# A change to a kernel

A Trainium2 kernel in Tile. Each change is traced through the code before it is run; then its result is given, and at the end why.

## The inputs

The reference program's inputs, by name, type and shape:

~~~text
x: float32 [4, 1024, 512]
cond_1024: float32 [4, 512]
mask_BxS_bf1: bool [4, 1024]
L0_cond_torus_dist: float32 [1, 1024, 1024]
L0_cond_ln1_g: float32 [512]
L0_cond_ln1_b: float32 [512]
L0_cond_Wqkv: float32 [512, 1536]
L0_cond_Wout: float32 [512, 512]
L0_cond_torus_scale: float32 [16]
L0_cond_ln2_g: float32 [512]
L0_cond_ln2_b: float32 [512]
L0_cond_W1: float32 [512, 2048]
L0_cond_b1: float32 [2048]
L0_cond_W2: float32 [2048, 512]
L0_cond_b2: float32 [512]
L0_cond_Wt: float32 [512, 1024]
L0_cond_bt: float32 [1024]
L1_cond_g1: float32 [512]
L1_cond_w_ada1: float32 [1024, 512]
L1_cond_b_ada1: float32 [1024]
L1_cond_w_qkv: float32 [1536, 512]
L1_cond_b_qkv: float32 [1536]
L1_cond_w_proj: float32 [512, 512]
L1_cond_b_proj: float32 [512]
L1_cond_g2: float32 [512]
L1_cond_w_ada2: float32 [1024, 512]
L1_cond_b_ada2: float32 [1024]
L1_cond_w_fc1: float32 [2048, 512]
L1_cond_b_fc1: float32 [2048]
L1_cond_w_fc2: float32 [512, 2048]
L1_cond_b_fc2: float32 [512]
~~~

## The kernel

This version passes the check below. Parts that the changes do not touch are left out, as marked.

~~~python
from contextlib import ExitStack
import concourse.bass as bass
import concourse.tile as tile
from concourse import mybir
from concourse._compat import with_exitstack
from concourse.masks import make_identity
F32 = mybir.dt.float32
BF16 = mybir.dt.bfloat16
U8 = mybir.dt.uint8
AF = mybir.ActivationFunctionType
ALU = mybir.AluOpType
AX = mybir.AxisListType
PSUM = bass.MemoryType.PSUM
DRAM = bass.MemoryType.DRAM
P = 128
B, L, D, H, F = 4, 1024, 512, 16, 2048
HD = D // H
KT = D // P
FT = F // P
LT = L // P
NT = B * LT
NHG = D // P
HPG = H // NHG
QC = 256
NQ = QC // P
EPS = 1e-5
# ... lines 27 to 29 left out
MAGIC = 12582912.0
SCALE = float(HD) ** -0.5
ALL = {
    mybir.EngineType.PE, mybir.EngineType.DVE, mybir.EngineType.Activation, mybir.EngineType.Pool
}
@with_exitstack
def two_blocks(ctx: ExitStack, tc: tile.TileContext, a: dict, out: bass.AP):
    nc = tc.nc
    const = ctx.enter_context(tc.tile_pool(name="const", bufs=1))
    dram = ctx.enter_context(tc.tile_pool(name="dram", bufs=1, space=DRAM))
# ... lines 40 to 43 left out
    def row(pool, name, parts=P):
        v = a[name]
        t = pool.tile([parts, v.shape[0]], F32, name=f"row_{name}")
        nc.scalar.dma_start(t, v.partition_broadcast(parts))
        return t
    ident = const.tile([P, P], F32, name="ident")
    make_identity(nc, ident)
    identb = const.tile([P, P], BF16, name="identb")
    nc.vector.tensor_copy(identb, ident)
    ones = const.tile([P, P], F32, name="ones")
# ... lines 54 to 58 left out
    eps_rms = const.tile([P, 1], F32, name="eps_rms")
    nc.gpsimd.memset(eps_rms, RMS_EPS)
    g1c, b1c = column("L0_cond_ln1_g", KT), column("L0_cond_ln1_b", KT)
    g2c, b2c = column("L0_cond_ln2_g", KT), column("L0_cond_ln2_b", KT)
    btc = column("L0_cond_bt", 2 * KT)
    bf1c = column("L0_cond_b1", FT)
# ... lines 65 to 67 left out
    ada_rows = {
        n: [dram.tile([2, D], F32, name=f"ada{n}_{b}") for b in range(B)] for n in (1, 2)
    }
    squares = const.tile([P, NT], F32, name="squares")
    wf1 = dram.tile([P, KT, F], BF16, name="wf1_q")
    wf2 = dram.tile([P, FT, D], BF16, name="wf2_q")
    x1, x2, x3 = (
        [dram.tile([P, D], F32, name=f"x{n}_{t}") for t in range(NT)] for n in (1, 2, 3)
    )
    def copy(i, o, x):
        if i % 2:
            nc.vector.tensor_copy(o, x)
        else:
            nc.scalar.copy(o, x)
    def norm_stats(small, xs):
        n = len(xs)
        mv = small.tile([P, n, 2], F32, name="mv")
        for i, x in enumerate(xs):
            st = small.tile([P, 6], F32, name="bnst")
            nc.vector.bn_stats(st, x)
            nc.vector.bn_aggr(mv[:, i, :], st)
        rstd = small.tile([P, n], F32, name="rstd")
# ... lines 90 to 161 stand in the diff
        stats, prep, qkv, project = parts
        heads, sums, pt, es, lows, o_tiles, mask, accs = {}, {}, {}, {}, {}, {}, {}, {}
        def start(u, j):
            es[u, j] = begin(u[0], u[1], u[2] * NQ + u[3], j)
        def scores(u, c):
            b, hg, qc, qi = u
            qt = qc * NQ + qi
            if c == 0:
                if qi == 0:
                    sums[b, hg, qc] = small.tile([P, NQ, HPG], F32, name="sums")
                lows[u] = small.tile([P, HPG, 2], F32, name="low")
            qT, kT, _ = heads[b, hg]
            s = [ps_s.tile([P, 512], F32, name="scores", tag="s") for _ in range(HPG)]
            for j in range(HPG):
                rows = slice(j * HD, (j + 1) * HD)
                nc.tensor.matmul(
                    s[j], lhsT=qT[rows, bass.ts(qt, P)], rhs=kT[rows, bass.ts(c, 512)],
                    start=True, stop=mask[b] is None,
# ... lines 180 to 191 left out
        def turn(u, j, h2, engine):
            b, hg, qc, qi = u
            if qi == 0:
                pt[b, hg, qc, j, h2] = pts.tile([P, LT // 2, QC], F32, name="pt", tag=f"pt{h2}")
            tr = ps_mm.tile([P, LT // 2, P], F32, name="tr", tag="mm")
            for k in range(LT // 2):
                nc.tensor.transpose(
                    tr[:, k, :], es[u, j][:, bass.ts(h2 * (LT // 2) + k, P)], ident
                )
            engine(pt[b, hg, qc, j, h2][:, :, bass.ts(qi, P)], tr)
# ... lines 202 to 204 left out
                accs[pair] = ps_acc.tile([P, 2, QC], F32, name="acc", tag="acc")
# ... lines 206 to 243 left out
        nu = L // P
        SL = 8
        n_stats, n_prep, n_qkv, n_proj = pieces
        plan = {}
        def spread(gen, n, first, last):
            slots = [s for s in range(first, last) if s % SL > 5 or (s % 4 and s // SL % 2 == 0)]
            for p in range(n):
                plan.setdefault(slots[p * len(slots) // n], []).append((gen, 1))
            plan.setdefault(last - 1, []).append((gen, 1000))
        def in_turn(*gens):
            gens = list(gens)
            while gens:
                gen = gens.pop(0)
                for free in gen:
                    yield free
                    if free:
                        gens.append(gen)
                        break
        for b in range(B):
            first = b * NHG * nu
# ... lines 264 to 271 stand in the diff
                if b and hg == 1:
                    both = in_turn(project(b - 1, o_tiles), gen)
                    spread(both, n_proj + n_qkv, SL * (at + 2) + 2, SL * (at + nu))
                else:
                    spread(gen, n_qkv, SL * (at + 1), SL * (at + nu))
        end = len(units)
        spread(project(B - 1, o_tiles), n_proj, SL * (end + 2) + 2, SL * (end + nu))
        for gen in (stats(0), prep(0), qkv(0, 0, heads)):
            for _ in gen:
                pass
        mask[0] = masked(0)
        for j in range(HPG):
            start(units[0], j)
        ready = None
        with tc.manual_schedule(engines=ALL):
            for i in range(end + nu):
                now = units[i] if i < end else None
                old = units[i - 1] if 0 < i <= end else None
                pair = units[i - 3][:3] if i % 2 and 3 <= i < end + 3 else None
# ... lines 291 to 329 left out
        nc.scalar.activation(e, e, AF.Exp, bias=low, scale=-1.0, accum_out=total)
    with ExitStack() as st:
        wp = st.enter_context(tc.tile_pool(name="l0w", bufs=1))
        wqkv = wp.tile([P, KT, 3 * D], F32, name="wqkv")
        wout = wp.tile([P, KT, D], F32, name="wout")
        xp = st.enter_context(tc.tile_pool(name="l0x", bufs=5))
# ... lines 336 to 339 left out
        with tc.tile_pool(name="mod", bufs=1) as ap, tc.tile_pool(
# ... lines 341 to 370 left out
        tmp = st.enter_context(tc.tile_pool(name="l0t", bufs=2))
        hp = st.enter_context(tc.tile_pool(name="l0h", bufs=1))
        qkvp = st.enter_context(tc.tile_pool(name="l0qkv", bufs=2))
        dp = st.enter_context(tc.tile_pool(name="l0d", bufs=2))
        sp = st.enter_context(tc.tile_pool(name="l0s", bufs=9))
        pts = st.enter_context(tc.tile_pool(name="l0pt", bufs=6))
        op = st.enter_context(tc.tile_pool(name="l0o", bufs=LT))
        small = st.enter_context(tc.tile_pool(name="l0small", bufs=4))
        ps_s = st.enter_context(tc.tile_pool(name="l0ps_s", bufs=4, space=PSUM))
        ps_mm = st.enter_context(tc.tile_pool(name="l0ps_mm", bufs=3, space=PSUM))
        ps_acc = st.enter_context(tc.tile_pool(name="l0ps_acc", bufs=1, space=PSUM))
        hT, rows = {}, {}
# ... lines 383 to 388 left out
        def stats(b):
            mv = small.tile([P, LT, 2], F32, name="mv")
            for t in range(LT):
                st = small.tile([P, 6], F32, name="bnst")
                nc.vector.bn_stats(st, load_x(b, t))
                nc.vector.bn_aggr(mv[:, t, :], st)
                yield True
            rstd = small.tile([P, LT], F32, name="rstd")
            nc.scalar.activation(rstd, mv[:, :, 1], AF.Sqrt, bias=eps_ln)
            nc.vector.reciprocal(rstd, rstd)
            rows[b] = mv, rstd
            yield True
        def prep(b):
            mv, rstd = rows.pop(b)
            hT[b] = hp.tile([P, KT, L], F32, name="hT")
            xs = []
            for t in range(LT):
                x = load_x(b, t)
                nc.vector.tensor_scalar(
                    x, x, mv[:, t, 0:1], rstd[:, t : t + 1], ALU.subtract, ALU.mult
                )
                xs.append(x)
# ... lines 411 to 416 stand in the diff
                        nc.tensor.transpose(tr[:, i, :], xs[i][:, bass.ts(k, P)], ident)
                    nc.scalar.activation(
                        hT[b][:, k, bass.ts(t // 4, 512)],
                        tr.rearrange("p t q -> p (t q)"),
                        AF.Identity,
                        scale=mod_a[:, k, b : b + 1],
                        bias=mod_b[:, k, b : b + 1],
                    )
                    yield True
                xs = []
        def qkv(b, hg, heads):
            qT = qkvp.tile([P, L], F32, name="qT")
            kT = qkvp.tile([P, L], F32, name="kT")
            v = qkvp.tile([P, LT, P], F32, name="v")
            heads[b, hg] = qT, kT, v
            for half in range(2):
                for n, o in ((0, qT), (1, kT)):
                    mm = ps_mm.tile([P, 512], F32, name="qk_ps", tag="mm")
                    for k in range(KT):
                        nc.tensor.matmul(
                            mm,
                            lhsT=wqkv[:, k, bass.ds(n * D + hg * P, P)],
                            rhs=hT[b][:, k, bass.ts(half, 512)],
                            start=(k == 0),
                            stop=(k == KT - 1),
                        )
                        if k < KT - 1:
                            yield False
                    if n == 0:
                        nc.scalar.mul(o[:, bass.ts(half, 512)], mm, -SCALE)
                    else:
                        nc.vector.tensor_copy(o[:, bass.ts(half, 512)], mm)
                    yield True
                mm = ps_mm.tile([P, 4, P], F32, name="v_ps", tag="mm")
                for i in range(4):
                    for k in range(KT):
                        nc.tensor.matmul(
                            mm[:, i, :],
                            lhsT=hT[b][:, k, bass.ts(half * 4 + i, P)],
                            rhs=wqkv[:, k, bass.ds(2 * D + hg * P, P)],
                            start=(k == 0),
                            stop=(k == KT - 1),
                        )
                    if i < 3:
                        yield False
                nc.scalar.copy(v[:, half * 4 : half * 4 + 4, :], mm)
                yield True
# ... lines 464 to 482 left out
        def project(b, o_tiles):
# ... lines 484 to 491 left out
            oT = turned(0)
            yield True
            for t in range(LT):
                x = load_x(b, t)
                after = turned(t + 1) if t + 1 < LT else None
                yield True
                mm = ps_mm.tile([P, D], F32, name="out_ps", tag="mm")
                for k in range(KT):
                    nc.tensor.matmul(
                        mm, lhsT=oT[:, k, :], rhs=wout[:, k, :],
                        start=(k == 0), stop=(k == KT - 1),
                    )
                    if k == 1:
                        yield False
                nc.vector.tensor_tensor(x, mm, x, ALU.add)
                nc.sync.dma_start(x1[b * LT + t], x)
                oT = after
                yield True
# ... lines 510 to 667 stand in the diff
        nc.gpsimd.tensor_tensor(xn, xn, rows[:, 1, :], ALU.add)
        return xn
    def ada_load(pool, n, b):
        t = pool.tile([P, 2, D], F32, name="ada")
# ... lines 672 to 762 stand in the diff
            return sp.tile([P, L], F32, name="e")
        def half_l1(e, low, c, s):
            nc.vector.tensor_scalar(
                e[:, bass.ts(c, 512)], s, -SCALE, low[:, 0:1] if c else 3.0e38,
                ALU.mult, ALU.min, accum_out=low[:, c : c + 1],
            )
        def project(b, o_tiles):
            oqs, oqTs, deq, xs = {}, {}, {}, {}
# ... lines 771 to 780 stand in the diff
                    for k in range(KT):
                        nc.tensor.matmul(
                            mm, lhsT=oqTs[t - 3][:, k, :], rhs=wp1[:, k, :],
                            start=(k == 0), stop=(k == KT - 1),
                        )
                    x = xs[t - 3]
                    nc.vector.scalar_tensor_tensor(x, mm, deq[t - 3], x, ALU.mult, ALU.add)
                    nc.gpsimd.tensor_tensor(x, x, bp, ALU.add)
                    nc.sync.dma_start(x3[b * LT + t - 3], x)
                if 0 <= t - 4:
                    at = b * LT + t - 4
                    sq = tmp.tile([P, D], F32, name="sq", bufs=1)
                    nc.scalar.activation(
                        sq, xs.pop(t - 4), AF.Square, accum_out=squares[:, at : at + 1]
                    )
                yield True
# ... lines 797 to 803 stand in the diff
        w1 = wp.tile([P, KT, F], BF16, name="wf1")
        w2 = wp.tile([P, FT, D], BF16, name="wf2")
        b1r = row(wp, "L1_cond_b_fc1")
        b2r = row(wp, "L1_cond_b_fc2")
        magic = wp.tile([P, 1], F32, name="magic")
        nc.gpsimd.memset(magic, MAGIC)
        small = st.enter_context(tc.tile_pool(name="f1small", bufs=6))
        ps_h = st.enter_context(tc.tile_pool(name="f1ps_h", bufs=2, space=PSUM))
        ps_tr = st.enter_context(tc.tile_pool(name="f1ps_tr", bufs=2, space=PSUM))
        ps_o = st.enter_context(tc.tile_pool(name="f1ps_o", bufs=2, space=PSUM))
        adap = st.enter_context(tc.tile_pool(name="f1ada", bufs=2))
        tmp = st.enter_context(tc.tile_pool(name="f1t", bufs=3))
        xp = st.enter_context(tc.tile_pool(name="f1x", bufs=LT + 2))
        rows, xs, xns, xqs, xqTs, hs, hqs, hqTs, outs = {}, {}, {}, {}, {}, {}, {}, {}, {}
        HALF = F // 2
        rstd = wp.tile([P, NT], F32, name="rms_f")
        nc.scalar.activation(rstd, squares, AF.Sqrt, bias=eps_rms, scale=1.0 / D)
        nc.vector.reciprocal(rstd, rstd)
        for k in range(KT):
            nc.sync.dma_start(w1[:, k, :], wf1[:, k, :])
        def normed(t):
            if t % LT == 0:
                rows[t // LT] = ada_load(adap, 2, t // LT)
            xs[t] = xp.tile([P, D], F32, name="xr")
            nc.sync.dma_start(xs[t], x3[t])
            xns[t] = modulate(tmp, xs[t], rstd[:, t : t + 1], rows[t // LT])
        def quantised(t):
# ... lines 831 to 837 stand in the diff
            xqs[t] = xq, deq
        def turned(t):
            xq, deq = xqs.pop(t)
            tr = ps_tr.tile([P, KT, P], BF16, name="tr_x", tag="tr")
            for k in range(KT):
                nc.tensor.transpose(tr[:, k, :], xq[:, bass.ts(k, P)], identb)
            xqT = tmp.tile([P, KT, P], BF16, name="xqT")
            nc.scalar.copy(xqT, tr)
            xqTs[t] = xqT, deq
        def hidden(t, half):
            xqT, deq = xqTs[t]
            if half == 0:
                hs[t] = tmp.tile([P, F], F32, name="h")
            mm = ps_h.tile([P, 2, 512], F32, name="h_ps")
            for c in range(2):
                for k in range(KT):
                    nc.tensor.matmul(
                        mm[:, c, :], lhsT=xqT[:, k, :],
                        rhs=w1[:, k, bass.ts(half * 2 + c, 512)],
                        start=(k == 0), stop=(k == KT - 1),
                    )
            h = hs[t][:, bass.ts(half, HALF)]
            nc.vector.scalar_tensor_tensor(
                h, mm.rearrange("p c n -> p (c n)"), deq, b1r[:, bass.ts(half, HALF)],
                ALU.mult, ALU.add,
            )
            nc.scalar.activation(h, h, AF.Gelu)
        def hidden_quantised(t):
# ... lines 866 to 872 stand in the diff
            hqs[t] = hq, deq
        def hidden_turned(t):
            hq, deq = hqs.pop(t)
            hqT = tmp.tile([P, FT, P], BF16, name="hqT")
            for half in range(2):
                tr = ps_tr.tile([P, FT // 2, P], BF16, name="tr_h", tag="tr")
                for k in range(FT // 2):
                    nc.tensor.transpose(
                        tr[:, k, :], hq[:, bass.ts(half * (FT // 2) + k, P)], identb
                    )
                nc.scalar.copy(hqT[:, bass.ts(half, FT // 2), :], tr)
            hqTs[t] = hqT, deq
        def second(t):
            hqT, deq = hqTs.pop(t)
            mm = ps_o.tile([P, D], F32, name="o_ps", tag="o")
            for k in range(FT):
                nc.tensor.matmul(
                    mm, lhsT=hqT[:, k, :], rhs=w2[:, k, :],
                    start=(k == 0), stop=(k == FT - 1),
                )
            outs[t] = mm, deq
# ... lines 894 to 899 left out
        with tc.manual_schedule(engines=ALL):
# ... lines 901 to 953 left out
~~~

## The check

Each version is built for the chip and then run in the instruction-level simulator with its race detector on. The run must end, and the outputs must be finite and agree with the reference within bounds. A version can fail by a data race, a semaphore race, a deadlock, NaN or inf, wrong values, a read of memory that it has not written, or a refusal by the build. The simulator fills memory that was never written with NaN and refuses most reads of bytes that still belong to an earlier tile. Tile gives a tile its slot at its first write; tiles of one tag take their slots in the order in which the code first writes them, while other ready work may be reordered; a deadlock over slots is found when the kernel is built.

## Change 1, to the kernel above

~~~diff
--- before.py
+++ after.py
@@ -90,72 +90,58 @@
         nc.scalar.activation(rstd, mv[:, :, 1], AF.Sqrt, bias=eps_ln)
         nc.vector.reciprocal(rstd, rstd)
         return mv, rstd
-    def quantise(small, src, dst, wmean, keep=1):
-        n = src.shape[0]
-        am = small.tile([n, 1], F32, name="am")
+    def quantise(small, src, dst, wmean, deq):
+        am = small.tile([src.shape[0], 1], F32, name="am")
         nc.vector.tensor_reduce(am, src, AX.X, ALU.max, apply_absolute_value=True)
-        s, deq = factors(small, am, wmean, keep)
+        s = factors(small, am, wmean, deq)
         nc.vector.tensor_scalar(src, src, s, MAGIC, ALU.mult, ALU.add)
         nc.gpsimd.tensor_scalar(dst, src, 1.0, -MAGIC, ALU.mult, ALU.add)
-        return deq
-    def factors(small, am, wmean, keep=1):
+    def factors(small, am, wmean, deq):
         n = am.shape[0]
         nc.vector.tensor_scalar(am, am, EPS, 1.0 / 127.0, ALU.max, ALU.mult)
         s = small.tile([n, 1], F32, name="qs")
         nc.vector.reciprocal(s, am)
-        deq = small.tile([n, 1], F32, name="deq", tag=f"deq_x{keep}", bufs=keep * small.bufs)
         nc.vector.tensor_scalar_mul(deq, am, wmean[:n])
-        return s, deq
-    def ternary(stage, small, psum, name, dsts):
-        src = a[name].rearrange("(t p) n -> p t n", p=P)
-        kt, n = src.shape[1], src.shape[2]
-        w = stage.tile([P, kt, n], F32, name="wstage", tag="wstage")
-        part = small.tile([P, kt], F32, name=f"part_{name}")
-        for t in range(kt):
-            nc.sync.dma_start(w[:, t, :], src[:, t, :])
-        for t in range(kt):
-            nc.vector.tensor_reduce(
-                part[:, t : t + 1], w[:, t, :], AX.X, ALU.add, apply_absolute_value=True
-            )
-        tot = psum.tile([P, kt], F32, name="mm", tag="mm")
-        nc.tensor.matmul(tot, lhsT=ones, rhs=part, start=True, stop=True)
-        mean = const.tile([P, 1], F32, name=f"mean_{name}")
-        nc.vector.tensor_reduce(mean, tot, AX.X, ALU.add)
-        nc.vector.tensor_scalar(mean, mean, 1.0 / (kt * P * n), EPS, ALU.mult, ALU.max)
-        s = small.tile([P, 1], F32, name=f"ws_{name}")
-        nc.vector.reciprocal(s, mean)
-        for t in range(kt):
-            nc.vector.tensor_scalar(w[:, t, :], w[:, t, :], s, 1.0, ALU.mult, ALU.min)
-            nc.vector.tensor_scalar(w[:, t, :], w[:, t, :], -1.0, MAGIC, ALU.max, ALU.add)
-            if t % 2:
-                nc.gpsimd.tensor_scalar(dsts[t], w[:, t, :], 1.0, -MAGIC, ALU.mult, ALU.add)
-            else:
-                nc.scalar.activation(dsts[t], w[:, t, :], AF.Copy, bias=-MAGIC)
-        return mean
-    def ternary_stream(stage, small, psum, src, dst, count):
-        part = small.tile([P, len(src)], F32, name="part_s")
-        for t, view in enumerate(src):
-            w = stage.tile([P, F], F32, name="wpiece")
-            nc.sync.dma_start(w, view)
+        return s
+    def ternary(stage, small, psum, mean, src, dst):
+        shape = list(src[0].shape)
+        size = shape[1] * shape[2]
+        def load(view):
+            w = stage.tile([P, F], F32, name="wpiece")[:, :size]
+            nc.sync.dma_start(w.rearrange("p (m n) -> p m n", m=shape[1]), view)
+            return w
+        part = small.tile([P, len(src)], F32, name="part", tag="part")
+        w = load(src[0])
+        for t in range(len(src)):
+            yield
+            after = load(src[t + 1]) if t + 1 < len(src) else None
             nc.vector.tensor_reduce(
                 part[:, t : t + 1], w, AX.X, ALU.add, apply_absolute_value=True
             )
-        tot = psum.tile([P, len(src)], F32, name="mm", tag="mm")
+            w = after
+        yield
+        tot = psum.tile([P, len(src)], F32, name="tot", tag="mm")
         nc.tensor.matmul(tot, lhsT=ones, rhs=part, start=True, stop=True)
-        mean = const.tile([P, 1], F32, name=f"mean_{count[0]}")
         nc.vector.tensor_reduce(mean, tot, AX.X, ALU.add)
-        nc.vector.tensor_scalar(mean, mean, 1.0 / count[1], EPS, ALU.mult, ALU.max)
-        s = small.tile([P, 1], F32, name="ws_s")
+        nc.vector.tensor_scalar(mean, mean, 1.0 / (len(src) * P * size), EPS, ALU.mult, ALU.max)
+        s = small.tile([P, 1], F32, name="ws", tag="ws")
         nc.vector.reciprocal(s, mean)
-        for view, to in zip(src, dst):
-            w = stage.tile([P, F], F32, name="wpiece")
-            nc.sync.dma_start(w, view)
+        w = load(src[0])
+        for t in range(len(src)):
+            yield
+            after = load(src[t + 1]) if t + 1 < len(src) else None
             nc.vector.tensor_scalar(w, w, s, 1.0, ALU.mult, ALU.min)
             nc.vector.tensor_scalar(w, w, -1.0, MAGIC, ALU.max, ALU.add)
-            q = stage.tile([P, F], BF16, name="wpiece_q")
-            nc.gpsimd.tensor_scalar(q, w, 1.0, -MAGIC, ALU.mult, ALU.add)
-            nc.sync.dma_start(to, q)
-        return mean
+            if isinstance(dst[t], tuple):
+                q = stage.tile([P, F], BF16, name="wpiece_q", bufs=1)[:, :size]
+                nc.gpsimd.tensor_scalar(q, w, 1.0, -MAGIC, ALU.mult, ALU.add)
+                nc.sync.dma_start(dst[t][0], q.rearrange("p (m n) -> p m n", m=shape[1]))
+            else:
+                nc.gpsimd.tensor_scalar(
+                    dst[t], w.rearrange("p (m n) -> p m n", m=shape[1]), 1.0, -MAGIC,
+                    ALU.mult, ALU.add,
+                )
+            w = after
     def attention(pools, parts, softmax, clean, masked, pieces, early):
         small, pts, ots, op, ps_s, ps_mm, ps_acc = pools
         begin, half, exp = softmax
@@ -264,8 +250,8 @@
             if b:
                 at = first - nu
                 spread(stats(b), n_stats, SL * (at - 2 * nu), SL * (at - nu if early else at))
-                spread(prep(b), n_prep, SL * (at - nu if early else at), SL * (at + 3))
-                spread(qkv(b, 0, heads), n_qkv, SL * (at + 3), SL * first)
+                spread(prep(b), n_prep, SL * (at - nu if early else at), SL * (at + 4))
+                spread(qkv(b, 0, heads), n_qkv, SL * (at + 4), SL * first)
             for hg in range(1, NHG):
                 at = first + (hg - 1) * nu
                 gen = qkv(b, hg, heads)
@@ -411,6 +397,8 @@
                 yield True
                 if t % 4 < 3:
                     continue
+                yield True
+                yield True
                 for k in range(KT):
                     tr = ps_mm.tile([P, 4, P], F32, name="tr_x", tag="mm")
                     for i in range(4):
@@ -510,158 +498,15 @@
         attention(
             (small, pts, tmp, op, ps_s, ps_mm, ps_acc), (stats, prep, qkv, project),
             (begin, half_l0, exponentials), clean, masked,
-            (LT + 1, LT + 2 * KT, 24, 1 + 3 * LT), early=False,
+            (LT + 1, LT + 2 * KT + 4, 24, 1 + 3 * LT), early=False,
         )
     w1p = ctx.enter_context(tc.tile_pool(name="l1w", bufs=1))
     wq1 = w1p.tile([P, KT, NHG, 3 * P], BF16, name="wq1")
     wp1 = w1p.tile([P, KT, D], BF16, name="wp1")
-    with ExitStack() as st:
-        wp = st.enter_context(tc.tile_pool(name="f0w", bufs=1))
-        w1 = wp.tile([P, KT, F], F32, name="w1")
-        w2 = wp.tile([P, FT, D], F32, name="w2")
-        hp = st.enter_context(tc.tile_pool(name="f0h", bufs=1))
-        xp = st.enter_context(tc.tile_pool(name="f0x", bufs=9))
-        tmp = st.enter_context(tc.tile_pool(name="f0t", bufs=3))
-        stage = st.enter_context(tc.tile_pool(name="f0st", bufs=1))
-        adap = st.enter_context(tc.tile_pool(name="f0ada", bufs=1))
-        pieces = st.enter_context(tc.tile_pool(name="f0pc", bufs=1))
-        small = st.enter_context(tc.tile_pool(name="f0small", bufs=2))
-        ps_mm = st.enter_context(tc.tile_pool(name="f0ps", bufs=4, space=PSUM))
-        ps_acc = st.enter_context(tc.tile_pool(name="f0ps_acc", bufs=1, space=PSUM))
-        TB = 4
-        b2r = row(wp, "L0_cond_b2")
-        def modulation(n, cqT, c_deq):
-            wb = adap.tile([P, KT, 2 * D], BF16, name="wada")
-            mean = ternary(
-                stage, adap, ps_mm, f"L1_cond_w_ada{n}", [wb[:, k, :] for k in range(KT)]
-            )
-            bias = row(adap, f"L1_cond_b_ada{n}", B)
-            gain = row(adap, f"L1_cond_g{n}", B)
-            deq = adap.tile([B, 1], F32, name="deq_a")
-            nc.vector.tensor_tensor(deq, c_deq, mean[:B], ALU.mult)
-            emb = adap.tile([B, 2, D], F32, name="emb")
-            for half in range(2):
-                e_ps = ps_mm.tile([B, D], F32, name="e_ps", tag="mm")
-                for k in range(KT):
-                    nc.tensor.matmul(
-                        e_ps, lhsT=cqT[:, k, :], rhs=wb[:, k, bass.ts(half, D)],
-                        start=(k == 0), stop=(k == KT - 1),
-                    )
-                nc.vector.scalar_tensor_tensor(
-                    emb[:, half, :], e_ps, deq, bias[:, bass.ts(half, D)], ALU.mult, ALU.add
-                )
-            nc.vector.scalar_tensor_tensor(
-                emb[:, 0, :], emb[:, 0, :], 1.0, gain, ALU.add, ALU.mult
-            )
-            for b in range(B):
-                nc.sync.dma_start(ada_rows[n][b], emb[b : b + 1, :, :])
-        def condition():
-            c = adap.tile([B, D], F32, name="cond")
-            nc.sync.dma_start(c, a["cond_1024"])
-            cq = adap.tile([B, D], BF16, name="cq")
-            one = adap.tile([P, 1], F32, name="one")
-            nc.gpsimd.memset(one, 1.0)
-            c_deq = quantise(adap, c, cq, one)
-            cqT_ps = ps_mm.tile([P, KT, B], BF16, name="cqT_ps", tag="mm")
-            for k in range(KT):
-                nc.tensor.transpose(cqT_ps[:, k, :], cq[:, bass.ts(k, P)], identb[:B, :B])
-            cqT = adap.tile([P, KT, B], BF16, name="cqT")
-            nc.vector.tensor_copy(cqT, cqT_ps)
-            return cqT, c_deq
-        def norm(blk):
-            xs = []
-            for i in range(TB):
-                x = xp.tile([P, D], F32, name="xr")
-                nc.sync.dma_start(x, x1[blk * TB + i])
-                xs.append(x)
-            mv, rstd = norm_stats(small, xs)
-            xh = []
-            for i in range(TB):
-                x = tmp.tile([P, D], F32, name="xh", bufs=5)
-                nc.vector.tensor_scalar(
-                    x, xs[i], mv[:, i, 0:1], rstd[:, i : i + 1], ALU.subtract, ALU.mult
-                )
-                xh.append(x)
-            return xs, xh
-        def turn(xh):
-            hT = hp.tile([P, KT, TB * P], F32, name="hT")
-            for k in range(KT):
-                tr = ps_mm.tile([P, TB, P], F32, name="tr", tag="mm")
-                for i in range(TB):
-                    nc.tensor.transpose(tr[:, i, :], xh[i][:, bass.ts(k, P)], ident)
-                nc.vector.tensor_scalar(
-                    hT[:, k, :], tr.rearrange("p t q -> p (t q)"),
-                    g2c[:, k : k + 1], b2c[:, k : k + 1], ALU.mult, ALU.add,
-                )
-            return hT
-        def ffn(blk, xs, hT):
-            accs = [ps_acc.tile([P, D], F32, name=f"acc{i}") for i in range(TB)]
-            hid = {}
-            for f in range(FT + 1):
-                if f < FT:
-                    mm = ps_mm.tile([P, TB * P], F32, name="h_ps", tag="mm")
-                    for k in range(KT):
-                        nc.tensor.matmul(
-                            mm, lhsT=w1[:, k, bass.ts(f, P)], rhs=hT[:, k, :],
-                            start=(k == 0), stop=(k == KT - 1),
-                        )
-                    hid[f] = tmp.tile([P, TB * P], F32, name="hid")
-                    nc.scalar.activation(
-                        hid[f], mm, AF.Gelu_apprx_tanh, bias=bf1c[:, f : f + 1]
-                    )
-                if f:
-                    g = hid.pop(f - 1)
-                    for i in range(TB):
-                        nc.tensor.matmul(
-                            accs[i], lhsT=g[:, bass.ts(i, P)], rhs=w2[:, f - 1, :],
-                            start=(f == 1), stop=(f == FT),
-                        )
-            for i in range(TB):
-                x = xs[i]
-                nc.vector.tensor_tensor(x, accs[i], x, ALU.add)
-                nc.gpsimd.tensor_tensor(x, x, b2r, ALU.add)
-                nc.sync.dma_start(x2[blk * TB + i], x)
-        xs, xh = norm(0)
-        for k in range(KT):
-            nc.sync.dma_start(w1[:, k, :], a["L0_cond_W1"][bass.ts(k, P), :])
-        for f in range(0, FT, 4):
-            nc.sync.dma_start(
-                w2[:, f : f + 4, :],
-                a["L0_cond_W2"][f * P : (f + 4) * P, :].rearrange("(t p) n -> p t n", p=P),
-            )
-        hT = turn(xh)
-        nblk = NT // TB
-        for blk in range(nblk):
-            xs_now = xs
-            if blk + 1 < nblk:
-                xs, xh = norm(blk + 1)
-            ffn(blk, xs_now, hT)
-            if blk + 1 < nblk:
-                hT = turn(xh)
-            if blk == 0:
-                mean_q = ternary(
-                    stage, small, ps_mm, "w_qkv",
-                    [wq1[:, k].rearrange("p g n -> p (g n)") for k in range(KT)],
-                )
-            if blk == 1:
-                mean_p = ternary(
-                    stage, small, ps_mm, "w_proj", [wp1[:, k, :] for k in range(KT)]
-                )
-            if blk in (2, 3):
-                if blk == 2:
-                    cond = condition()
-                modulation(blk - 1, *cond)
-            if blk == 4:
-                mean_1 = ternary_stream(
-                    pieces, small, ps_mm, [a["w_fc1"][bass.ts(k, P), :] for k in range(KT)],
-                    [wf1[:, k, :] for k in range(KT)], ("fc1", D * F),
-                )
-            if blk == 5:
-                w_fc2 = a["w_fc2"].rearrange("(t p) n -> p t n", p=P)
-                mean_2 = ternary_stream(
-                    pieces, small, ps_mm, [w_fc2[:, bass.ts(k, KT), :] for k in range(KT)],
-                    [wf2[:, bass.ts(k, KT), :] for k in range(KT)], ("fc2", D * F),
-                )
+    mv2 = w1p.tile([P, NT, 2], F32, name="mv2")
+    rms2 = w1p.tile([P, NT], F32, name="rms2")
+    means = {n: w1p.tile([P, 1], F32, name=f"mean_{n}") for n in ("q", "p", "a1", "a2", 1, 2)}
+    xqT, deqs = {}, {}
     def modulate(pool, x, rstd, rows):
         xn = pool.tile([P, D], F32, name="xn")
         nc.vector.scalar_tensor_tensor(xn, x, rstd, rows[:, 0, :], ALU.mult, ALU.mult)
@@ -672,91 +517,266 @@
         for i in range(2):
             nc.sync.dma_start(t[:, i, :], ada_rows[n][b][i].partition_broadcast(P))
         return t
+    def row_scale(b, n):
+        at = slice(b * LT, (b + n) * LT)
+        mean, r = mv2[:, at, 0], rms2[:, at]
+        nc.vector.tensor_tensor(r, mean, mean, ALU.mult)
+        nc.vector.tensor_tensor(r, r, mv2[:, at, 1], ALU.add)
+        nc.scalar.activation(r, r, AF.Sqrt, bias=eps_rms)
+        nc.vector.reciprocal(r, r)
+    def turn_bf16(psum, q, dst):
+        tr = psum.tile([P, KT, P], BF16, name="tr_q", tag="mm")
+        for k in range(KT):
+            nc.tensor.transpose(tr[:, k, :], q[:, bass.ts(k, P)], identb)
+        nc.scalar.copy(dst, tr)
+    def quantised_input(b, pools):
+        adap, xp, tmp, small, psum, home = pools
+        rows = ada_load(adap, 1, b)
+        xqT[b] = home.tile([P, KT, L], BF16, name="xqT")
+        deqs[b] = w1p.tile([P, LT], F32, name="deqs", bufs=2)
+        xns, xqs = {}, {}
+        for t in range(LT + 4):
+            if t < LT:
+                at = b * LT + t
+                x = xp.tile([P, D], F32, name="xr")
+                nc.sync.dma_start(x, x2[at])
+                xns[t] = modulate(tmp, x, rms2[:, at : at + 1], rows)
+            if 0 <= t - 2 < LT:
+                xqs[t - 2] = tmp.tile([P, D], BF16, name="xq")
+                quantise(
+                    small, xns.pop(t - 2), xqs[t - 2], means["q"], deqs[b][:, t - 2 : t - 1]
+                )
+            if 0 <= t - 4 < LT:
+                turn_bf16(psum, xqs.pop(t - 4), xqT[b][:, :, bass.ts(t - 4, P)])
+            yield True
+    TB = 4
     with ExitStack() as st:
+        wp = st.enter_context(tc.tile_pool(name="f0w", bufs=1))
+        w1 = wp.tile([P, KT, F], F32, name="w1")
+        w2 = wp.tile([P, FT, D], F32, name="w2")
+        hp = st.enter_context(tc.tile_pool(name="f0h", bufs=2))
+        xp = st.enter_context(tc.tile_pool(name="f0x", bufs=2 * TB))
+        xin = st.enter_context(tc.tile_pool(name="f0xin", bufs=2))
+        tmp = st.enter_context(tc.tile_pool(name="f0t", bufs=3))
+        stage = st.enter_context(tc.tile_pool(name="f0st", bufs=2))
+        adap = st.enter_context(tc.tile_pool(name="f0ada", bufs=1))
+        small = st.enter_context(tc.tile_pool(name="f0small", bufs=2))
+        ps_mm = st.enter_context(tc.tile_pool(name="f0ps", bufs=4, space=PSUM))
+        ps_acc = st.enter_context(tc.tile_pool(name="f0ps_acc", bufs=1, space=PSUM))
+        b2r = row(wp, "L0_cond_b2")
+        def groups(name, m):
+            view = a[name].rearrange("(t p) n -> p t n", p=P)
+            return [view[:, bass.ts(t, m), :] for t in range(view.shape[1] // m)]
+        def modulation(n, cqT, c_deq):
+            wb = adap.tile([P, KT, 2 * D], BF16, name="wada")
+            yield from ternary(
+                stage, small, ps_mm, means[f"a{n}"], groups(f"L1_cond_w_ada{n}", 2),
+                [wb[:, bass.ts(t, 2), :] for t in range(2)],
+            )
+            bias = row(adap, f"L1_cond_b_ada{n}", B)
+            gain = row(adap, f"L1_cond_g{n}", B)
+            deq = adap.tile([B, 1], F32, name="deq_a")
+            nc.vector.tensor_tensor(deq, c_deq, means[f"a{n}"][:B], ALU.mult)
+            emb = adap.tile([B, 2, D], F32, name="emb")
+            yield
+            for half in range(2):
+                yield
+                e_ps = ps_mm.tile([B, D], F32, name="e_ps", tag="mm")
+                for k in range(KT):
+                    nc.tensor.matmul(
+                        e_ps, lhsT=cqT[:, k, :], rhs=wb[:, k, bass.ts(half, D)],
+                        start=(k == 0), stop=(k == KT - 1),
+                    )
+                nc.vector.scalar_tensor_tensor(
+                    emb[:, half, :], e_ps, deq, bias[:, bass.ts(half, D)], ALU.mult, ALU.add
+                )
+            nc.vector.scalar_tensor_tensor(
+                emb[:, 0, :], emb[:, 0, :], 1.0, gain, ALU.add, ALU.mult
+            )
+            for b in range(B):
+                nc.sync.dma_start(ada_rows[n][b], emb[b : b + 1, :, :])
+        def beside():
+            yield from ternary(
+                stage, small, ps_mm, means["q"], groups("w_qkv", 1),
+                [wq1[:, k].rearrange("p g n -> p (g n)").unsqueeze(1) for k in range(KT)],
+            )
+            c = adap.tile([B, D], F32, name="cond")
+            nc.sync.dma_start(c, a["cond_1024"])
+            one = adap.tile([P, 1], F32, name="one")
+            nc.gpsimd.memset(one, 1.0)
+            yield
+            cq = adap.tile([B, D], BF16, name="cq")
+            c_deq = adap.tile([B, 1], F32, name="c_deq")
+            quantise(small, c, cq, one, c_deq)
+            yield
+            cqT_ps = ps_mm.tile([P, KT, B], BF16, name="cqT_ps", tag="mm")
+            for k in range(KT):
+                nc.tensor.transpose(cqT_ps[:, k, :], cq[:, bass.ts(k, P)], identb[:B, :B])
+            cqT = adap.tile([P, KT, B], BF16, name="cqT")
+            nc.vector.tensor_copy(cqT, cqT_ps)
+            for n in (1, 2):
+                yield from modulation(n, cqT, c_deq)
+            yield
+            row_scale(0, 1)
+            yield from quantised_input(0, (adap, xin, tmp, small, ps_mm, w1p))
+            yield from ternary(
+                stage, small, ps_mm, means["p"], groups("w_proj", 4), [wp1],
+            )
+            for n, m, w in ((1, 1, wf1), (2, 4, wf2)):
+                yield from ternary(
+                    stage, small, ps_mm, means[n], groups(f"w_fc{n}", m),
+                    [(w[:, bass.ts(t, m), :], None) for t in range(KT)],
+                )
+        def norm(blk):
+            xs = []
+            for i in range(TB):
+                x = xp.tile([P, D], F32, name="xr")
+                nc.sync.dma_start(x, x1[blk * TB + i])
+                xs.append(x)
+            mv, rstd = norm_stats(small, xs)
+            xh = []
+            for i in range(TB):
+                x = tmp.tile([P, D], F32, name="xh", bufs=4)
+                nc.vector.tensor_scalar(
+                    x, xs[i], mv[:, i, 0:1], rstd[:, i : i + 1], ALU.subtract, ALU.mult
+                )
+                xh.append(x)
+            return xs, xh
+        def turn(xh, hT, k):
+            tr = ps_mm.tile([P, TB, P], F32, name="tr", tag="mm")
+            for i in range(TB):
+                nc.tensor.transpose(tr[:, i, :], xh[i][:, bass.ts(k, P)], ident)
+            nc.vector.tensor_scalar(
+                hT[:, k, :], tr.rearrange("p t q -> p (t q)"),
+                g2c[:, k : k + 1], b2c[:, k : k + 1], ALU.mult, ALU.add,
+            )
+        def first(hT, hid, f):
+            mm = ps_mm.tile([P, TB * P], F32, name="h_ps", tag="mm")
+            for k in range(KT):
+                nc.tensor.matmul(
+                    mm, lhsT=w1[:, k, bass.ts(f, P)], rhs=hT[:, k, :],
+                    start=(k == 0), stop=(k == KT - 1),
+                )
+            hid[f] = tmp.tile([P, TB * P], F32, name="hid")
+            nc.scalar.activation(hid[f], mm, AF.Gelu_apprx_tanh, bias=bf1c[:, f : f + 1])
+        def second(accs, hid, f):
+            g = hid.pop(f)
+            for i in range(TB):
+                nc.tensor.matmul(
+                    accs[i], lhsT=g[:, bass.ts(i, P)], rhs=w2[:, f, :],
+                    start=(f == 0), stop=(f == FT - 1),
+                )
+        def finish(blk, xs, accs):
+            for i in range(TB):
+                x = xs[i]
+                nc.vector.tensor_tensor(x, accs[i], x, ALU.add)
+                nc.gpsimd.tensor_tensor(x, x, b2r, ALU.add)
+                nc.sync.dma_start(x2[blk * TB + i], x)
+        def measure(blk, xs):
+            for i in range(TB):
+                bn = small.tile([P, 6], F32, name="bnst")
+                nc.vector.bn_stats(bn, xs[i])
+                nc.vector.bn_aggr(mv2[:, blk * TB + i, :], bn)
+        nblk = NT // TB
+        xs, xh = norm(0)
+        for k in range(KT):
+            nc.sync.dma_start(w1[:, k, :], a["L0_cond_W1"][bass.ts(k, P), :])
+        for f in range(0, FT, 4):
+            nc.sync.dma_start(
+                w2[:, f : f + 4, :],
+                a["L0_cond_W2"][f * P : (f + 4) * P, :].rearrange("(t p) n -> p t n", p=P),
+            )
+        hT = hp.tile([P, KT, TB * P], F32, name="hT")
+        for k in range(KT):
+            turn(xh, hT, k)
+        work = beside()
+        with tc.manual_schedule(engines=ALL):
+            hid, done = {}, None
+            for blk in range(nblk):
+                accs = [ps_acc.tile([P, D], F32, name=f"acc{i}") for i in range(TB)]
+                for f in range(FT):
+                    first(hT, hid, f)
+                    if f:
+                        second(accs, hid, f - 1)
+                    if f == 2 and done:
+                        measure(*done)
+                    if f == 4 and blk + 1 < nblk:
+                        xs_next, xh = norm(blk + 1)
+                        hT_next = hp.tile([P, KT, TB * P], F32, name="hT")
+                    if 8 <= f < 8 + KT and blk + 1 < nblk:
+                        turn(xh, hT_next, f - 8)
+                    if blk or f > 2:
+                        next(work, None)
+                second(accs, hid, FT - 1)
+                finish(blk, xs, accs)
+                done = blk, xs
+                if blk + 1 < nblk:
+                    xs, hT = xs_next, hT_next
+            measure(*done)
+            for _ in work:
+                pass
+    with ExitStack() as st:
+        sp = st.enter_context(tc.tile_pool(name="a1s", bufs=9))
+        pts = st.enter_context(tc.tile_pool(name="a1pt", bufs=6))
+        qkvp = st.enter_context(tc.tile_pool(name="a1qkv", bufs=2))
+        hp = st.enter_context(tc.tile_pool(name="a1h", bufs=1))
         cp = st.enter_context(tc.tile_pool(name="a1c", bufs=1))
         bq = row(cp, "b_qkv")
         bp = row(cp, "L1_cond_b_proj")
-        adap = st.enter_context(tc.tile_pool(name="a1ada", bufs=2))
+        adap = st.enter_context(tc.tile_pool(name="a1ada", bufs=1))
         tmp = st.enter_context(tc.tile_pool(name="a1t", bufs=3))
-        hp = st.enter_context(tc.tile_pool(name="a1h", bufs=2))
-        qkvp = st.enter_context(tc.tile_pool(name="a1qkv", bufs=2))
         xp = st.enter_context(tc.tile_pool(name="a1x", bufs=5))
-        sp = st.enter_context(tc.tile_pool(name="a1s", bufs=9))
-        pts = st.enter_context(tc.tile_pool(name="a1pt", bufs=6))
         op = st.enter_context(tc.tile_pool(name="a1o", bufs=LT))
         small = st.enter_context(tc.tile_pool(name="a1small", bufs=4))
         ps_s = st.enter_context(tc.tile_pool(name="a1ps_s", bufs=4, space=PSUM))
         ps_mm = st.enter_context(tc.tile_pool(name="a1ps_mm", bufs=3, space=PSUM))
         ps_acc = st.enter_context(tc.tile_pool(name="a1ps_acc", bufs=1, space=PSUM))
-        xqT, deqs, rms = {}, {}, {}
         def load_x2(b, t):
             x = xp.tile([P, D], F32, name="xr")
             nc.sync.dma_start(x, x2[b * LT + t])
             return x
-        def turn_bf16(i, q, dst):
-            tr = ps_mm.tile([P, KT, P], BF16, name="tr_q", tag="mm")
-            for k in range(KT):
-                nc.tensor.transpose(tr[:, k, :], q[:, bass.ts(k, P)], identb)
-            copy(i, dst, tr)
+        row_scale(1, B - 1)
         def stats(b):
-            rstd = small.tile([P, LT], F32, name="rms")
-            for t in range(LT):
-                sq = tmp.tile([P, D], F32, name="sq", bufs=1)
-                nc.scalar.activation(
-                    sq, load_x2(b, t), AF.Square, accum_out=rstd[:, t : t + 1]
-                )
-                yield True
-            nc.scalar.activation(rstd, rstd, AF.Sqrt, bias=eps_rms, scale=1.0 / D)
-            nc.vector.reciprocal(rstd, rstd)
-            rms[b] = rstd
-            yield True
+            return iter(())
         def prep(b):
-            rstd = rms.pop(b)
-            rows = ada_load(adap, 1, b)
-            xqT[b] = hp.tile([P, KT, L], BF16, name="xqT")
-            deqs[b] = []
-            xns, xqs = {}, {}
-            for t in range(LT + 4):
-                if t < LT:
-                    xns[t] = modulate(tmp, load_x2(b, t), rstd[:, t : t + 1], rows)
-                if 0 <= t - 2 < LT:
-                    xqs[t - 2] = tmp.tile([P, D], BF16, name="xq")
-                    deqs[b].append(
-                        quantise(small, xns.pop(t - 2), xqs[t - 2], mean_q, keep=4)
-                    )
-                if 0 <= t - 4 < LT:
-                    turn_bf16(0, xqs.pop(t - 4), xqT[b][:, :, bass.ts(t - 4, P)])
-                yield True
+            home = hp if b % 2 else w1p
+            return quantised_input(b, (adap, xp, tmp, small, ps_mm, home)) if b else iter(())
         def qkv(b, hg, heads):
             qkT = qkvp.tile([P, 2, L], F32, name="qkT")
             v = qkvp.tile([P, LT, P], F32, name="v")
             heads[b, hg] = qkT[:, 0, :], qkT[:, 1, :], v
             cols = bq[:, bass.ts(hg, 3 * P)]
-            for pair in range(LT // 2):
-                qk = tmp.tile([P, 2, 2 * P], F32, name="qk", bufs=2)
-                for i in range(2):
-                    t = pair * 2 + i
-                    mm = ps_mm.tile([P, 3 * P], F32, name="qkv_ps", tag="mm")
-                    for k in range(KT):
-                        nc.tensor.matmul(
-                            mm, lhsT=xqT[b][:, k, bass.ts(t, P)], rhs=wq1[:, k, hg, :],
-                            start=(k == 0), stop=(k == KT - 1),
+            qks = {}
+            for pair in range(LT // 2 + 1):
+                if pair < LT // 2:
+                    qk = qks[pair] = tmp.tile([P, 2, 2 * P], F32, name="qk", bufs=2)
+                    for i in range(2):
+                        t = pair * 2 + i
+                        mm = ps_mm.tile([P, 3 * P], F32, name="qkv_ps", tag="mm")
+                        for k in range(KT):
+                            nc.tensor.matmul(
+                                mm, lhsT=xqT[b][:, k, bass.ts(t, P)], rhs=wq1[:, k, hg, :],
+                                start=(k == 0), stop=(k == KT - 1),
+                            )
+                        deq = deqs[b][:, t : t + 1]
+                        nc.vector.scalar_tensor_tensor(
+                            qk[:, i, :], mm[:, : 2 * P], deq, cols[:, : 2 * P],
+                            ALU.mult, ALU.add,
                         )
-                    nc.vector.scalar_tensor_tensor(
-                        qk[:, i, :], mm[:, : 2 * P], deqs[b][t], cols[:, : 2 * P],
-                        ALU.mult, ALU.add,
-                    )
-                    nc.vector.scalar_tensor_tensor(
-                        v[:, t, :], mm[:, 2 * P :], deqs[b][t], cols[:, 2 * P :],
-                        ALU.mult, ALU.add,
-                    )
-                    yield True
+                        nc.vector.scalar_tensor_tensor(
+                            v[:, t, :], mm[:, 2 * P :], deq, cols[:, 2 * P :],
+                            ALU.mult, ALU.add,
+                        )
+                        yield True
+                if pair == 0:
+                    continue
+                qk = qks.pop(pair - 1)
                 tr = ps_mm.tile([P, 2, 2, P], F32, name="tr_qk", tag="mm")
                 for n in range(2):
                     for i in range(2):
                         nc.tensor.transpose(tr[:, n, i, :], qk[:, i, bass.ts(n, P)], ident)
                 nc.scalar.copy(
-                    qkT[:, :, bass.ts(pair, 2 * P)], tr.rearrange("p n i q -> p n (i q)")
+                    qkT[:, :, bass.ts(pair - 1, 2 * P)], tr.rearrange("p n i q -> p n (i q)")
                 )
                 yield True
         def begin(b, hg, qt, j):
@@ -771,10 +791,11 @@
             for t in range(LT + 4):
                 if t < LT:
                     oqs[t] = tmp.tile([P, D], BF16, name="xq")
-                    deq[t] = quantise(small, o_tiles.pop((b, t)), oqs[t], mean_p)
+                    deq[t] = small.tile([P, 1], F32, name="deq")
+                    quantise(small, o_tiles.pop((b, t)), oqs[t], means["p"], deq[t])
                 if 0 <= t - 1 < LT:
                     oqTs[t - 1] = tmp.tile([P, KT, P], BF16, name="oqT")
-                    turn_bf16(0, oqs.pop(t - 1), oqTs[t - 1])
+                    turn_bf16(ps_mm, oqs.pop(t - 1), oqTs[t - 1])
                     xs[t - 1] = load_x2(b, t - 1)
                 if 0 <= t - 3 < LT:
                     mm = ps_mm.tile([P, D], F32, name="out_ps", tag="mm")
@@ -797,7 +818,7 @@
         attention(
             (small, pts, tmp, op, ps_s, ps_mm, ps_acc), (stats, prep, qkv, project),
             (begin, half_l1, exponentials), nc.scalar.copy, lambda b: None,
-            (LT + 1, LT + 4, 12, LT + 4), early=True,
+            (0, LT + 4, 12, LT + 4), early=True,
         )
     with ExitStack() as st:
         wp = st.enter_context(tc.tile_pool(name="f1w", bufs=1))
@@ -831,7 +852,8 @@
             xn = xns.pop(t)
             am = small.tile([P, 1], F32, name="am")
             nc.vector.tensor_reduce(am, xn, AX.X, ALU.max, apply_absolute_value=True)
-            s, deq = factors(small, am, mean_1)
+            deq = small.tile([P, 1], F32, name="deq_x")
+            s = factors(small, am, means[1], deq)
             nc.scalar.activation(xn, xn, AF.Identity, bias=magic, scale=s)
             xq = tmp.tile([P, D], BF16, name="xq")
             nc.scalar.activation(xq, xn, AF.Copy, bias=-MAGIC)
@@ -866,7 +888,8 @@
             h = hs.pop(t)
             am = small.tile([P, 1], F32, name="am")
             nc.vector.tensor_reduce(am, h, AX.X, ALU.max, apply_absolute_value=True)
-            s, deq = factors(small, am, mean_2)
+            deq = small.tile([P, 1], F32, name="deq_h")
+            s = factors(small, am, means[2], deq)
             nc.gpsimd.tensor_scalar(h, h, s, MAGIC, ALU.mult, ALU.add)
             hq = tmp.tile([P, F], BF16, name="hq")
             nc.gpsimd.tensor_scalar(hq, h, 1.0, -MAGIC, ALU.mult, ALU.add)
~~~

### Trace

1. Hunks in order.
 - `quantise`/`factors`: the caller passes `deq`; tags `deq_x{keep}` go.
 - `ternary` becomes a generator over `wpiece` (2 slots) and `wpiece_q` (1 slot), writing a `mean` tile.
 - Plan: `prep` ends at `at + 4`; L0 `prep` gains two yields per half, piece count +4.
 - `w1p` gains `mv2` [P, 32, 2], `rms2` [P, 32], six means, `xqT` and `deqs`.
 - `row_scale` and `quantised_input` are new; `turn_bf16` moves out of the a1 block.
 - Block f0: hand-ordered under `tc.manual_schedule`, with `work = beside()` advanced once per `f`; `measure` fills `mv2`.
 - Block a1: `stats` is empty, `prep(0)` is empty, `xqT` alternates between `w1p` and `hp`, and `qkv` delays its transposes by one pair.
 - f1: `deq_x` and `deq_h` tags.

2. `quantise` and `factors`. Does every caller supply a written target? `nc.vector.tensor_scalar_mul(deq, am, wmean[:n])` writes it. For the condition `n` is 4, `c_deq` is [4, 1], and `one` has been memset. In `quantised_input` the target is one column of `deqs[b]`. These shapes agree.

3. `ternary` slots. At trip t, `w` is live and `after` is loaded, so two `wpiece` tiles are live. The tile two trips back had its last reader in an earlier trip. At the last trip no load is made. `part` columns 0 to len-1 are all written before the matmul reads them. With `groups("w_qkv", 1)` the size is 1536; with m=2 on ada it is 2048; with m=4 on `w_proj` and `w_fc2` it is 2048. All are at most F = 2048.

4. L0 `prep` count: 8 tile yields, then per half 2 extra plus KT = 4, making 8 + 12 = 20. The call passes `LT + 2 * KT + 4` = 20. Equal.

5. PSUM in f0: `ps_mm` takes 4 banks and `acc0` to `acc3` take 4, so 8 of 8. `accs` of block blk+1 is first written by `second(accs, hid, 0)` at f=1, after `finish(blk)` in code order. The PE waits there on VectorE, and that VectorE work needs nothing later from the PE.

6. Other f0 slots. `xr` has 8: `norm(blk + 1)` at f=4 follows `measure(*done)` at f=2, so block blk-1 has had its last reader. `xh` has 4, read by `turn` at f = 8 to 11. `xn` has three live (t, t-1, t-2) in 3 slots; `xq` likewise. `hT` has two in 2. No cycle shows.

7. Space in f0, bytes per partition: f0w 67584, hp 16384, xp 16384, xin 4096, tmp 23552, stage 20480, adap about 31904, small about 448, w1p about 25216, visible const about 1700. The sum is about 207750. The Trainium skill's SBUF page gives about 208 KiB usable, that is 212992. Some const lines are left out, so the remaining 5.2 KB cannot be closed exactly, but nothing printed exceeds it.

8. Does `row_scale(0, 1)` read only measured columns? It takes `at = slice(b * LT, (b + n) * LT)` = 0:8 and reads `mv2[:, at, 0]` and `mv2[:, at, 1]`. The writer is `nc.vector.bn_aggr(mv2[:, blk * TB + i, :], bn)`: block 0 writes columns 0 to 3, block 1 writes 4 to 7. The call is `if f == 2 and done: measure(*done)`, so columns 0 to 3 come at blk 1, f=2 and columns 4 to 7 at blk 2, f=2.

9. When does the generator reach `row_scale`? The line `if blk or f > 2: next(work, None)` gives 13 calls in block 0 (f = 3 to 15) and 16 in block 1. Call 29 is therefore blk 1, f=15; blk 2, f=2 is call 32.

10. Yields before `row_scale`. `ternary` gives 2·len + 1.
 - `w_qkv`: len 4, so 9.
 - After the memset: 10. After `quantise`: 11.
 - `modulation(1)`: ternary len 2 gives 5, one after `emb`, two in the `half` loop, so 8: total 19.
 - `modulation(2)`: 8 more, total 27.
 - The bare `yield` before `row_scale`: 28.

 So `row_scale(0, 1)` runs in call 29, at blk 1, f=15. That is before `second(accs, hid, FT - 1)`, `finish(1, ...)` and the `measure` of block 1, three calls too early.

11. Can anything move the write ahead of the read? VectorE is in `ALL`, so the hand-made order stands, and in code order the read of columns 4 to 7 has no earlier writer on which a dependency could be built. `mv2` is one tile for the whole pool, written only by `measure`, with no memset. The read `nc.vector.tensor_tensor(r, mean, mean, ALU.mult)` therefore takes bytes that no instruction has written. They are either untouched or still carry data of the closed L0 pools. Both make it a bad read, and `rms2` columns 4 to 7 would carry the result into `modulate` for t = 4 to 7.

12. Does `x2` itself fare better? `x2[4]` is read at t=4, in call 33 (blk 2, f=3), after `finish(1)`. That order is sound, so only the statistics are early.

13. Remaining places. In a1, `row_scale(1, B - 1)` reads columns 8 to 31, all measured once the final `measure(*done)` has run. `xqT[b]` alternates homes while `qkv(b - 1, 3)` still reads the other; `deqs` has 2 slots. L1 `qkv` yields 8 + 4 = 12, as passed. `qk` has two live in 2 slots. With zero pieces `stats` only adds an exhausted generator. In f1, `deq_x` and `deq_h` have 6 slots each, ample for the printed use.

14. Weighing: the early read of `mv2[:, 4:8, :]` follows from fixed loop counts and holds on every schedule. NaN downstream would be its consequence if the bytes are untouched, but the unwritten read itself is met first. The forecast is a failure by a read of memory never written or still holding another tile's data.

Verdict before the run: it reads memory that it has not written, or goes out of bounds (chance of passing: 4 in 100).

### Result

The version read memory that it had not written, or went out of bounds.

~~~text
RuntimeError: Attempt to read data for sbuf tensor mv2_17712 (id: 1697) accessed memory that's potentially conflicting with
  - wqkv_201 (line 319, id: 22)
~~~

## Trying a fix

Steps 8 to 11 found it: `mv2_17712` (id 1697) is read by `row_scale(0, 1)` in call 29, before `measure` fills columns 4 to 7; those bytes still belong to `wqkv_201` (id 22, line 319). The repair must put 31 yields ahead of the read.

~~~diff
--- before.py
+++ after.py
@@ -618,9 +618,9 @@
                 yield from modulation(n, cqT, c_deq)
             yield
+            yield from ternary(
+                stage, small, ps_mm, means["p"], groups("w_proj", 4), [wp1],
+            )
             row_scale(0, 1)
             yield from quantised_input(0, (adap, xin, tmp, small, ps_mm, w1p))
-            yield from ternary(
-                stage, small, ps_mm, means["p"], groups("w_proj", 4), [wp1],
-            )
             for n, m, w in ((1, 1, wf1), (2, 4, wf2)):
                 yield from ternary(
~~~

The `w_proj` ternary has one group and gives 3 yields, so 28 becomes 31 and `row_scale(0, 1)` runs in call 32. That is blk 2, f=2, where `measure(*done)` stands before `next(work, None)`. No tile or yield is added in total, so space is unchanged and 61 yields fit 125 calls. The margin is zero calls, but code order suffices. The risk left is a later fault, in a1 or f1, that the early stop hid. Chance of passing: 86 in 100.

The patched version passed the check.

The run confirms that the read in call 32 finds its columns written and that no second fault lay in a1 or f1; it was not run on a chip. The patch cures the fault by order alone: `quantised_input(0, ...)` starts three calls later and `w_proj` comes earlier. "must put 31 yields ahead" is a minimum, and only while `measure(*done)` stays at `f == 2`. Were `measure` placed right after `finish(1, ...)` at the end of block 1, 29 yields would be enough. Nothing printed needs the same mend: `row_scale(1, B - 1)` follows the final `measure(*done)`.

## Why change 1 failed

The deciding rule comes from the code and the stated check: most reads of bytes that still belong to an earlier tile are refused, and for a read to depend on a write, the writer must stand earlier in the code. Before the change `stats` in a1 filled its own `rstd` by `accum_out` and read it afterwards.

By the code a chip would be harmed too (not run): columns 4 to 7 of `rms2` would come from leftover bytes, and no later `row_scale` recomputes them.

The trace in hindsight. Steps 8 to 10 decided it, and they hold. Step 11 left open whether the bytes were "untouched or still carry data of the closed L0 pools"; the message settles it for the latter. Its claim that the order under `tc.manual_schedule` stands is an assumption, though without an earlier writer no order could help. Step 7 stayed open over left-out const lines; that the patched version passed, with the same tiles, settles that the pools fit. The runs showed no second fault.

To carry over. When a generator is advanced a fixed number of times beside a hand-ordered loop, count its yields up to each read of a tile that the loop fills, and compare that call with the trip that writes the last column read.
